# A change to a kernel

A Trainium2 kernel in Tile for eight cores. Each change is traced through the code before it is run; then its result is given, and at the end why.

## The inputs

From the reference program:

~~~python
kernel_name = 'mk_prb_d1_jaxref_r8_8b841f'
~~~

The reference program's inputs, by name, type and shape, before any split over the cores:

~~~text
L0_attn_x: bfloat16 [4, 1024, 128]
L0_attn_W_in: bfloat16 [128, 128]
L0_attn_Kx: bfloat16 [64, 1, 3]
L0_attn_Kz: bfloat16 [64, 1, 3]
L0_attn_W_xproj: bfloat16 [24, 64]
L0_attn_W_dt: bfloat16 [64, 8]
L0_attn_b_dt: bfloat16 [64]
L0_attn_A_log: bfloat16 [64, 8]
L0_attn_D: bfloat16 [64]
L0_attn_W_out: bfloat16 [128, 128]
L0_ffn_w12: bfloat16 [8, 512, 128]
L0_ffn_w3: bfloat16 [8, 128, 256]
L0_ffn_gate_w: bfloat16 [8, 128]
~~~

## The kernel

This version passes the check below.

~~~python
import ml_dtypes
import numpy as np
import concourse.bass as bass
from concourse import mybir
A = mybir.ActivationFunctionType
OP = mybir.AluOpType
BF = mybir.dt.bfloat16
F32 = mybir.dt.float32
ALL = ("core_a", "core_b", "hbm")
LNEXP = "natural_log_exp_and_others"
SILU = "silu_and_others"
def input_shard_spec():
    return {
        "L0_attn_x": (("core_a", "core_b"), None, None),
        "L0_attn_W_dt": ("hbm", None),
        "L0_attn_b_dt": ("hbm",),
        "L0_attn_A_log": ("hbm", None),
        "L0_ffn_w12": (ALL, None, None),
        "L0_ffn_w3": (ALL, None, None),
    }
def _consts():
    c = np.zeros((128, 128 + 64 + 256 + 256), np.float32)
    c[:, :128] = np.eye(128)
    for k in range(2):
        for p in range(128):
            c[p, 128 + 32 * k + 16 * k + p // 8] = -1.0
        for h in range(2):
            for ch in range(16):
                c[32 * h + 16 * k + ch, 192 + 128 * k + 8 * ch:192 + 128 * k + 8 * ch + 8] = 1.0
    c[:, 576:] = 1.0
    for h in range(2):
        for s in range(8):
            c[32 * h + s, 448 + s:576:8] = 1.0
    return c.astype(ml_dtypes.bfloat16)
ON_POOL = (0, 1, 2, 3, 4, 5)
LAG = 3
Y0, Y1, YO = 3, 6, 11
def kernel(tc, ins, outs):
    nc = tc.nc
    E = mybir.EngineType
    x = ins["L0_attn_x"]
    out = outs[0]
    cscratch = nc.dram_tensor("cscratch", [64, 512], BF)
    cdram = nc.inline_tensor(_consts(), name="consts")
    with (
        tc.sbuf_pool(name="sb", bufs=1) as sb,
        tc.psum_pool(name="ps", bufs=1) as ps,
        tc.manual_schedule(engines={E.PE, E.Activation, E.DVE, E.Pool, E.SP}),
    ):
        def T(shape, dt, name):
            return sb.tile(shape, dt, name=name)
        def P(tag, shape, dt, name):
            return ps.tile(shape, dt, name=name, tag=tag, bufs={"m": 1, "h1": 2, "h2": 3, "po": 2}[tag])
        X = T([128, 4, 2, 128], BF, "X")
        Xo = T([128, 2, 2, 128], BF, "Xo")
        w12n = T([128, 2, 2, 128], BF, "w12n")
        w3n = T([128, 256], BF, "w3n")
        cst = T([128, 704], BF, "cst")
        win = T([128, 128], BF, "win")
        kk = T([128, 3], BF, "kk")
        wx0 = T([24, 64], BF, "wx0")
        al = T([128, 2], BF, "al")
        bdt = T([64, 1], BF, "bdt")
        wdtn = T([32, 8], BF, "wdtn")
        won = T([128, 128], BF, "won")
        dcb = T([128, 1], BF, "dcb")
        gwn = T([8, 128], BF, "gwn")
        ident = cst[:, :128]
        def xsrc(h):
            return x[0, 512 * h:512 * h + 512, :].rearrange("(b p j) d -> p b j d", p=128, j=2)
        nc.sync.dma_start(out=X[:, 0:2], in_=xsrc(0))
        nc.scalar.dma_start(out=X[:, 2:4], in_=xsrc(1))
        nc.sync.dma_start(out=w12n[:], in_=ins["L0_ffn_w12"][0].rearrange("(g p j) d -> p g j d", g=2, j=2))
        nc.scalar.dma_start(out=cst[:], in_=cdram[:])
        nc.sync.dma_start(out=w3n[:], in_=ins["L0_ffn_w3"][0])
        nc.scalar.dma_start(out=win[:], in_=ins["L0_attn_W_in"][:, :])
        nc.gpsimd.dma_start(out=kk[0:64, :], in_=ins["L0_attn_Kx"][:, 0, :])
        nc.gpsimd.dma_start(out=kk[64:128, :], in_=ins["L0_attn_Kz"][:, 0, :])
        nc.scalar.dma_start(out=wx0[:], in_=ins["L0_attn_W_xproj"][:, :])
        nc.gpsimd.dma_start(out=al[:], in_=ins["L0_attn_A_log"][:, :].flatten().rearrange("(k p) -> p k", k=2))
        nc.gpsimd.dma_start(out=gwn[:], in_=ins["L0_ffn_gate_w"][:, :])
        nc.gpsimd.dma_start(out=wdtn[:], in_=ins["L0_attn_W_dt"][:, :])
        pid = nc.partition_id(engines=[E.SP, E.DVE])
        half = pid % 2
        nc.sync.dma_start(
            out=Xo[:],
            in_=x[0, bass.ds(half * 512, 512), :].rearrange("(b p j) d -> p b j d", p=128, j=2),
        )
        nc.sync.dma_start(out=won[:], in_=ins["L0_attn_W_out"][:, :])
        nc.gpsimd.memset(dcb[:], 1.0)
        for h in range(2):
            nc.gpsimd.dma_start(out=bdt[32 * h:32 * h + 32, :], in_=ins["L0_attn_b_dt"][:].unsqueeze(1))
        nc.gpsimd.dma_start(out=dcb[0:64, :], in_=ins["L0_attn_D"][:].unsqueeze(1))
        nc.scalar.preload_act_table_set(LNEXP)
        eps = T([128, 1], F32, "eps")
        nc.vector.memset(eps[:], 1e-5)
        xnT = T([128, 1026], BF, "xnT")
        nc.vector.memset(xnT[:, 0:1], 0.0)
        nc.vector.memset(xnT[:, 1025:1026], 0.0)
        wall = T([128, 8, 768], BF, "wall")
        ysend = T([32, 1024], BF, "ysend")
        yall = T([32, 2, 8, 512], BF, "yall")
        res = [T([128, 256], BF, f"res{b}") for b in range(2)]
        rall = [T([128, 8, 256], BF, f"rall{b}") for b in range(2)]
        with tc.collective(replica_groups=[list(range(8))],
                           shared_outs=[wall[:], yall[:], rall[0][:], rall[1][:]], sems=5) as cc:
            s_w, s_y0, s_y1, s_0, s_1 = cc.sems
            pe1 = P("po", [128, 6, 128], BF, "pe1")
            for g in range(2):
                for j in range(2):
                    nc.tensor.transpose(pe1[:, 2 * g + j, :], w12n[:, g, j, :], ident)
            for j in range(2):
                nc.tensor.transpose(pe1[:, 4 + j, :], w3n[:, j::2], ident)
            st = T([128, 8, 6], F32, "st")
            rstd = T([128, 8], F32, "rstd")
            nb = T([128, 8], F32, "nb")
            m2 = T([128, 8], F32, "m2")
            d1 = T([128, 8], F32, "d1")
            q1 = T([128, 8], F32, "q1")
            lv = T([128, 8], F32, "lv")
            xn = T([128, 8, 128], BF, "xn")
            Xv = X[:].rearrange("p b j d -> p (b j) d")
            for i in range(8):
                nc.vector.bn_stats(st[:, i, :], Xv[:, i, :])
            nc.vector.tensor_tensor(d1[:], st[:, :, 1], st[:, :, 4], op=OP.subtract)
            nc.vector.tensor_tensor(q1[:], st[:, :, 2], st[:, :, 5], op=OP.add)
            nc.vector.tensor_tensor(d1[:], d1[:], d1[:], op=OP.mult)
            nc.vector.scalar_tensor_tensor(q1[:], d1[:], 32.0, q1[:], op0=OP.mult, op1=OP.add)
            nc.vector.tensor_tensor(m2[:], st[:, :, 1], st[:, :, 4], op=OP.add)
            a_abs = T([128, 2], F32, "a_abs")
            nc.scalar.activation(a_abs[:], al[:], A.Abs)
            a_e = T([128, 2], F32, "a_e")
            nc.scalar.activation(a_e[:], a_abs[:], A.Exp, scale=-1.0)
            a_l = T([128, 2], F32, "a_l")
            nc.scalar.activation(a_l[:], a_e[:], A.Ln, bias=1.0)
            nc.scalar.activation(lv[:], q1[:], A.Ln, scale=1.0 / 128, bias=eps[:])
            nc.scalar.activation(rstd[:], lv[:], A.Exp, scale=-0.5)
            wsend = T([128, 768], BF, "wsend")
            nc.scalar.activation(wsend[:], pe1[:].rearrange("p a b -> p (a b)"), A.Copy)
            inc = cc.remote_dma_broadcast_einops(wall[:], wsend[:], remote_sem=s_w, repeat="R p f -> S p R f")
            cc.wait_inc(s_w, inc, acquire=[wall[:]])
            nc.scalar.preload_act_table_set(SILU)
            wxr = T([24, 2, 2, 32], BF, "wxr")
            nc.vector.tensor_copy(wxr[:, :, 0, :], wx0[:, bass.ds(half * 32, 32)].unsqueeze(1).to_broadcast([24, 2, 32]))
            nc.vector.tensor_copy(wxr[:, :, 1, :], wx0[:, bass.ds(32 - half * 32, 32)].unsqueeze(1).to_broadcast([24, 2, 32]))
            pxw = P("m", [128, 24], BF, "pxw")
            nc.tensor.transpose(pxw[:], wxr[:].rearrange("r a b c -> r (a b c)"), cst[0:24, 0:24])
            pdt = P("h2", [8, 32], BF, "pdt")
            nc.tensor.transpose(pdt[:], wdtn[:], cst[0:32, 0:32])
            pgw = P("h2", [128, 8], BF, "pgw")
            nc.tensor.transpose(pgw[:], gwn[:], cst[0:8, 0:8])
            kf = T([128, 3], F32, "kf")
            nc.vector.tensor_copy(kf[:], kk[:])
            wk = T([128, 3, 128], BF, "wk")
            for k in range(3):
                nc.vector.tensor_scalar(wk[:, k, :], win[:], kf[:, k:k + 1], None, op0=OP.mult)
            nc.vector.scalar_tensor_tensor(nb[:], m2[:], -0.5, rstd[:], op0=OP.mult, op1=OP.mult)
            pw = P("po", [128, 3, 128], BF, "pw")
            for k in range(3):
                nc.tensor.transpose(pw[:, k, :], wk[:, k, :], ident)
            pr = P("h2", [128, 4, 128], BF, "pr")
            for i in range(4):
                nc.tensor.transpose(pr[:, i, :], Xo[:, i // 2, i % 2, :], ident)
            px = [P("h1", [128, 4, 128], BF, f"px{h}") for h in range(2)]
            wkR = T([128, 3, 64], BF, "wkR")
            wkT = T([128, 3, 128], BF, "wkT")
            def norm(eng, i):
                eng.tensor_scalar(xn[:, i, :], Xv[:, i, :], rstd[:, i:i + 1], nb[:, i:i + 1], op0=OP.mult, op1=OP.add)
            for i in (3, 7):
                norm(nc.gpsimd, i)
            for i in (0, 1, 2):
                norm(nc.vector, i)
            gwT = T([128, 8], BF, "gwT")
            nc.vector.tensor_copy(gwT[:], pgw[:])
            nc.vector.tensor_copy(wkR[:, :, 0:32], pw[:, :, bass.ds(half * 32, 32)])
            for i in (4, 5, 6):
                norm(nc.vector, i)
            nc.vector.tensor_copy(wkR[:, :, 32:64], pw[:, :, bass.ds(32 - half * 32, 32)])
            for i in range(8):
                nc.tensor.transpose(px[i // 4][:, i % 4, :], xn[:, i, :], ident)
            def xnT_out(h):
                return xnT[:, 1 + 512 * h:513 + 512 * h].rearrange("q (b p j) -> q b j p", b=2, j=2)
            nc.scalar.activation(xnT_out(0), px[0][:].rearrange("q (b j) p -> q b j p", b=2), A.Copy)
            xr = T([128, 4, 128], BF, "xr")
            nc.scalar.activation(xr[:], pr[:], A.Copy)
            nc.vector.tensor_copy(xnT_out(1), px[1][:].rearrange("q (b j) p -> q b j p", b=2))
            nc.scalar.activation(wkT[:], pw[:], A.Copy)
            wdtT = T([8, 32], BF, "wdtT")
            nc.vector.tensor_copy(wdtT[:], pdt[:])
            wbc = T([128, 2, 16], BF, "wbc")
            nc.vector.tensor_copy(wbc[:], pxw[:, 8:24].unsqueeze(1).to_broadcast([128, 2, 16]))
            bdf = T([64, 1], F32, "bdf")
            nc.gpsimd.tensor_copy(bdf[:], bdt[:])
            dcf = T([128, 1], F32, "dcf")
            nc.gpsimd.tensor_copy(dcf[:], dcb[:])
            pg = P("h2", [128, 5, 8], F32, "pg")
            nc.tensor.matmul(pg[:, 4, :], lhsT=cst[:, 576:704], rhs=gwT[:], start=True, stop=False, skip_group_check=True)
            for i in range(4):
                nc.tensor.matmul(pg[:, i, :], lhsT=xr[:, i, :], rhs=gwT[:], start=False, stop=(i == 3), skip_group_check=True)
            rsto = T([128, 4], F32, "rsto")
            nc.vector.tensor_copy(rsto[:], rstd[:, bass.ds(half * 4, 4)])
            mo = T([128, 4], F32, "mo")
            nc.vector.tensor_copy(mo[:], m2[:, bass.ds(half * 4, 4)])
            cor = T([128, 4, 8], F32, "cor")
            nc.vector.tensor_tensor(cor[:], pg[:, 4:5, :].to_broadcast([128, 4, 8]), mo[:].unsqueeze(2).to_broadcast([128, 4, 8]), op=OP.mult)
            sc = T([128, 4, 8], F32, "sc")
            nc.vector.scalar_tensor_tensor(sc[:], cor[:], -0.5, pg[:, 0:4, :], op0=OP.mult, op1=OP.add)
            top = T([128, 4, 8], F32, "top")
            for i in range(4):
                nc.vector.max(top[:, i, :], sc[:, i, :])
            mid = T([128, 4], F32, "mid")
            nc.vector.tensor_tensor(mid[:], top[:, :, 0], top[:, :, 1], op=OP.add)
            mk = T([128, 4, 8], F32, "mk")
            nc.vector.tensor_tensor(mk[:], sc[:], top[:, :, 1:2].to_broadcast([128, 4, 8]), op=OP.is_ge)
            th = T([128, 4, 8], F32, "th")
            nc.vector.scalar_tensor_tensor(th[:], mid[:].unsqueeze(2).to_broadcast([128, 4, 8]), -0.5, sc[:],
                                           op0=OP.mult, op1=OP.add)
            nc.vector.tensor_tensor(th[:], th[:], rsto[:].unsqueeze(2).to_broadcast([128, 4, 8]), op=OP.mult)
            pc = P("h1", [128, 512], F32, "pc")
            for h in range(2):
                for k in range(3):
                    nc.tensor.matmul(pc[64 * h:64 * h + 64, :], lhsT=wkR[:, k, :], rhs=xnT[:, 512 * h + k:512 * h + k + 512],
                                     start=(k == 0), stop=(k == 2))
            xb = T([128, 512], BF, "xb")
            nc.scalar.activation(xb[:], pc[:], A.Silu)
            xe = T([128, 2, 1024], BF, "xe")
            for h in range(2):
                for k in range(2):
                    nc.sync.dma_start(
                        out=xe[:, k, 512 * h:512 * h + 512],
                        in_=xb[64 * h + 16 * k:64 * h + 16 * k + 16, :].unsqueeze(1).to_broadcast([16, 8, 512]))
            pmd = P("m", [128, 32], F32, "pmd")
            nc.tensor.matmul(pmd[:], lhsT=wxr[0:8].rearrange("r a b c -> r (a b c)"), rhs=wdtT[:], start=True, stop=True)
            wdt = T([128, 32], BF, "wdt")
            nc.vector.tensor_copy(wdt[:], pmd[:])
            nc.scalar.activation(th[:], th[:], A.Tanh)
            gt = T([128, 4, 8], BF, "gt")
            nc.vector.scalar_tensor_tensor(gt[:], th[:], 1.0, mk[:], op0=OP.add, op1=OP.mult)
            pbc = P("po", [64, 512], F32, "pbc")
            for h in range(2):
                nc.tensor.matmul(pbc[32 * h:32 * h + 32, :], lhsT=wbc[64 * h:64 * h + 64].rearrange("q r n -> q (r n)"),
                                 rhs=xb[64 * h:64 * h + 64, :], start=True, stop=True)
            pgt = P("h1", [8, 4, 128], BF, "pgt")
            for i in range(4):
                nc.tensor.transpose(pgt[:, i, :], gt[:, i, :], ident)
            pd = P("po", [64, 512], F32, "pd")
            for h in range(2):
                nc.tensor.matmul(pd[32 * h:32 * h + 32, :], lhsT=wdt[64 * h:64 * h + 64, :], rhs=xb[64 * h:64 * h + 64, :],
                                 start=True, stop=True)
            bct = T([64, 512], BF, "bct")
            nc.scalar.activation(bct[:], pbc[:], A.Tanh)
            nc.sync.dma_start(out=cscratch[:, :], in_=bct[:])
            gtT = T([8, 512], BF, "gtT")
            nc.vector.tensor_scalar(gtT[:], pgt[:].rearrange("e i p -> e (i p)"), 0.5, None, op0=OP.mult)
            gbc = T([128, 8, 512], BF, "gbc")
            for e in range(8):
                (nc.gpsimd, nc.sync)[e % 2].dma_start(out=gbc[:, e, :], in_=gtT[e:e + 1, :].unsqueeze(1).to_broadcast([1, 128, 512]))
            ce = T([128, 1024], BF, "ce")
            for h in range(2):
                nc.sync.dma_start(
                    out=ce[:, 512 * h:512 * h + 512],
                    in_=cscratch[32 * h + 8:32 * h + 16, :].unsqueeze(0).to_broadcast([16, 8, 512]))
            xnTo = T([128, 514], BF, "xnTo")
            nc.vector.tensor_copy(xnTo[:], xnT[:, bass.ds(half * 512, 514)])
            xF = T([128, 2, 2, 128], BF, "xF")
            nc.vector.tensor_copy(xF[:], xnTo[:, 1:513].rearrange("q (b p j) -> q b j p", b=2, j=2))
            peb = [P("h2", [128, 512], F32, f"peb{h}") for h in range(2)]
            for h in range(2):
                nc.tensor.matmul(peb[h][:], lhsT=cst[32 * h:32 * h + 32, 448:576], rhs=bct[32 * h:32 * h + 32, :], start=True, stop=True)
            nc.scalar.preload_act_table_set(LNEXP)
            na = T([128, 2], F32, "na")
            nc.vector.scalar_tensor_tensor(na[:], al[:], 0.0, a_l[:], op0=OP.max, op1=OP.add)
            nc.vector.tensor_scalar(na[:], na[:], 1e-4, -1.0, op0=OP.add, op1=OP.mult)
            pwo = P("h1", [128, 128], BF, "pwo")
            nc.tensor.transpose(pwo[:], won[:], ident)
            pwy = P("m", [32, 2, 128], BF, "pwy")
            for h in range(2):
                nc.tensor.transpose(pwy[:, h, :], won[:, 32 * h:32 * h + 32], ident)
            q = T([128, 2, 1024], BF, "q")
            dec = T([128, 2, 1024], F32, "dec")
            u = T([128, 2, 1024], BF, "u")
            drv = T([128, 2, 1024], F32, "drv")
            ss = T([128, 2, 1024], BF, "ss")
            xg = T([128, 8, 512], BF, "xg")
            xFf = xF[:].rearrange("q b j p -> q (b j p)")
            steps = [(0, 0), (1, 0), (0, 1), (1, 1)]
            for k, h in steps[:2]:
                s = slice(512 * h, 512 * h + 512)
                nc.vector.tensor_tensor(u[:, k, s], peb[h][:], xe[:, k, s], op=OP.mult)
            et = T([64, 512], F32, "et")
            nc.scalar.activation(et[:], pd[:], A.Exp, bias=bdf[:])
            nc.vector.tensor_scalar(et[:], et[:], float(np.expm1(1e-4)), float(np.expm1(1.0)), op0=OP.max, op1=OP.min)
            woD = T([128, 128], BF, "woD")
            nc.scalar.activation(woD[:], pwo[:], A.Copy, scale=dcf[:])
            woY = T([32, 2, 128], BF, "woY")
            nc.scalar.activation(woY[:], pwy[:], A.Copy)
            delta = T([64, 512], BF, "delta")
            nc.scalar.activation(delta[:], et[:], A.Ln, bias=1.0)
            for k, h in steps[2:]:
                s = slice(512 * h, 512 * h + 512)
                nc.vector.tensor_tensor(u[:, k, s], peb[h][:], xe[:, k, s], op=OP.mult)
            for k, h in steps:
                s = slice(512 * h, 512 * h + 512)
                pq = P(("h1", "h2")[h], [128, 512], F32, "pq")
                nc.tensor.matmul(pq[:], lhsT=cst[32 * h:32 * h + 32, 192 + 128 * k:320 + 128 * k],
                                 rhs=delta[32 * h:32 * h + 32, :], start=True, stop=True)
                nc.scalar.activation(dec[:, k, s], pq[:], A.Exp, scale=na[:, k:k + 1])
            nc.scalar.preload_act_table_set(SILU)
            pz = P("m", [128, 512], F32, "pz")
            for k in range(3):
                nc.tensor.matmul(pz[:], lhsT=wkT[:, k, :], rhs=xnTo[:, k:k + 512], start=(k == 0), stop=(k == 2))
            xz = T([128, 512], BF, "xz")
            nc.scalar.activation(xz[:], pz[:], A.Silu)
            def gate(e, eng):
                eng.tensor_tensor(xg[:, e, :], xFf, gbc[:, e, :], op=OP.mult)
            gi = 0
            for e in (0, 2, 4):
                gate(e, nc.gpsimd)
            for h in range(2):
                s = slice(512 * h, 512 * h + 512)
                def clamp(k):
                    nc.vector.tensor_scalar(dec[:, k, s], dec[:, k, s], 1e-4, None, op0=OP.max)
                def drive(k):
                    nc.vector.scalar_tensor_tensor(drv[:, k, s], dec[:, k, s], 1.0, u[:, k, s], op0=OP.subtract, op1=OP.mult)
                def scan(k):
                    init = 0.0 if h == 0 else ss[:, k, 511:512]
                    nc.vector.tensor_tensor_scan(ss[:, k, s], dec[:, k, s], drv[:, k, s], init, op0=OP.mult, op1=OP.add)
                def outm(k):
                    nc.vector.tensor_tensor(q[:, k, s], ss[:, k, s], ce[:, s], op=OP.mult)
                clamp(0)
                drive(0)
                clamp(1)
                scan(0)
                drive(1)
                if h == 0:
                    gate(1, nc.vector)
                scan(1)
                outm(0)
                if h == 0:
                    gate(3, nc.vector)
                    gate(5, nc.vector)
                else:
                    gate(6, nc.vector)
                    gate(7, nc.vector)
                outm(1)
            def send_y(h):
                py = P("m", [32, 512], F32, "py")
                for k in range(2):
                    nc.tensor.matmul(py[:], lhsT=cst[:, 128 + 32 * k:160 + 32 * k], rhs=q[:, k, 512 * h:512 * h + 512],
                                     start=(k == 0), stop=(k == 1))
                nc.scalar.activation(ysend[:, 512 * h:512 * h + 512], py[:], A.Copy)
                sem = (s_y0, s_y1)[h]
                inc = cc.remote_dma_broadcast_einops(yall[:, h], ysend[:, 512 * h:512 * h + 512], remote_sem=sem,
                                                     repeat="R c t -> S c R t")
                cc.wait_inc(sem, inc, acquire=[yall[:, h]])
            po = [P("po", [128, 2, 128], F32, f"po{b}") for b in range(2)]
            def start_po():
                for b in range(2):
                    nc.tensor.matmul(po[b][:].rearrange("p a d -> p (a d)"), lhsT=ident, rhs=Xo[:, b].rearrange("p j d -> p (j d)"),
                                     start=True, stop=False, skip_group_check=True)
                    for j in range(2):
                        nc.tensor.matmul(po[b][:, j, :], lhsT=xz[:, 256 * b + j:256 * b + 256:2], rhs=woD[:], start=False, stop=False,
                                         skip_group_check=True)
            yo = T([32, 2, 512], BF, "yo")
            def get_y():
                yf = yall[:].rearrange("c h r t -> c (h r t)")
                for h in range(2):
                    nc.vector.tensor_copy(yo[:, h, :], yf[:, bass.ds(half * 4096 + (pid // 2) * 1024 + h * 512, 512)])
            def add_y(b):
                for j in range(2):
                    for h in range(2):
                        nc.tensor.matmul(po[b][:, j, :], lhsT=yo[:, h, 256 * b + j:256 * b + 256:2], rhs=woY[:, h, :],
                                         start=False, stop=(j == 1 and h == 1), skip_group_check=True)
                nc.scalar.activation(res[b][:], po[b][:].rearrange("p a d -> p (a d)"), A.Copy)
                sem = (s_0, s_1)[b]
                inc = cc.remote_dma_broadcast_einops(rall[b][:], res[b][:], remote_sem=sem, repeat="R p f -> S p R f")
                cc.wait_inc(sem, inc, acquire=[rall[b][:]])
                ov = out[:, :, :].rearrange("g (h b p j) d -> b p (g h) (j d)", h=2, b=2, j=2)
                nc.sync.dma_start(out=ov[b], in_=rall[b][:])
            units = [(b, e) for b in range(2) for e in range(8)]
            hids, sl1s = {}, {}
            def up1(i):
                b, e = units[i]
                h1 = P("h1", [128, 2, 256], F32, "h1")
                for c in range(2):
                    nc.tensor.matmul(h1[:, c, :], lhsT=wall[:, e, 128 * c:128 * c + 128],
                                     rhs=xF[:, b].rearrange("q j p -> q (j p)"), start=(c == 0), stop=(c == 1), skip_group_check=True)
                sl1s[i] = sb.tile([128, 2, 256], BF, name="sl1", tag="sl1", bufs=10)
                nc.scalar.activation(sl1s[i][:], h1[:], A.Silu)
            def up2(i):
                b, e = units[i]
                h2 = P("h2", [128, 2, 256], F32, "h2")
                for c in range(2):
                    nc.tensor.matmul(h2[:, c, :], lhsT=wall[:, e, 256 + 128 * c:384 + 128 * c],
                                     rhs=xg[:, e, 256 * b:256 * b + 256], start=(c == 0), stop=(c == 1), skip_group_check=True)
                hid = sb.tile([128, 2, 256], BF, name="hid", tag="hid", bufs=10)
                hids[i] = hid
                if i in ON_POOL:
                    h2s = sb.tile([128, 2, 256], BF, name="h2s", tag="h2s", bufs=6)
                    nc.scalar.activation(h2s[:], h2[:], A.Copy)
                    nc.gpsimd.tensor_tensor(hid[:], h2s[:], sl1s[i][:], op=OP.mult)
                else:
                    nc.vector.tensor_tensor(hid[:], h2[:], sl1s[i][:], op=OP.mult)
            def down(i):
                b, e = units[i]
                for j in range(2):
                    for c in range(2):
                        nc.tensor.matmul(po[b][:, j, :], lhsT=hids[i][:, c, 128 * j:128 * j + 128],
                                         rhs=wall[:, e, 512 + 128 * c:640 + 128 * c], start=False, stop=False, skip_group_check=True)
            up1(0)
            up1(1)
            for i in range(16):
                up2(i)
                if i + 2 < 16:
                    up1(i + 2)
                if i == LAG - 1:
                    start_po()
                if i >= LAG:
                    down(i - LAG)
                if i == Y0:
                    send_y(0)
                if i == Y1:
                    send_y(1)
                if i == YO:
                    get_y()
                    add_y(0)
            for i in range(16 - LAG, 16):
                down(i)
            add_y(1)
~~~

## The check

Each version is built for the chip and then run in the instruction-level simulator with its race detector on. The run must end, and the outputs must be finite and agree with the reference within bounds. A version can fail by a data race, a semaphore race, a deadlock, NaN or inf, wrong values, a read of memory that it has not written, or a refusal by the build. The simulator fills memory that was never written with NaN and refuses most reads of bytes that still belong to an earlier tile. Tile gives a tile its slot at its first write; tiles of one tag take their slots in the order in which the code first writes them, while other ready work may be reordered; a deadlock over slots is found when the kernel is built.

## Change 1, to the kernel above

~~~diff
--- before.py
+++ after.py
@@ -2,6 +2,8 @@
 import numpy as np
 import concourse.bass as bass
 from concourse import mybir
+from concourse.libnrt import PhysicalAddress
+from concourse.replica_groups import get_dma_mask_from_physical, logical_to_physical_core_id
 A = mybir.ActivationFunctionType
 OP = mybir.AluOpType
 BF = mybir.dt.bfloat16
@@ -18,6 +20,10 @@
         "L0_ffn_w12": (ALL, None, None),
         "L0_ffn_w3": (ALL, None, None),
     }
+def _phys(arm, rank):
+    return logical_to_physical_core_id(arm.logical - arm.logical % 8 + rank)
+def _mask(arm, src, dst):
+    return get_dma_mask_from_physical(_phys(arm, src), _phys(arm, dst))
 def _consts():
     c = np.zeros((128, 128 + 64 + 256 + 256), np.float32)
     c[:, :128] = np.eye(128)
@@ -373,10 +379,15 @@
                                          start=False, stop=(j == 1 and h == 1), skip_group_check=True)
                 nc.scalar.activation(res[b][:], po[b][:].rearrange("p a d -> p (a d)"), A.Copy)
                 sem = (s_0, s_1)[b]
-                inc = cc.remote_dma_broadcast_einops(rall[b][:], res[b][:], remote_sem=sem, repeat="R p f -> S p R f")
-                cc.wait_inc(sem, inc, acquire=[rall[b][:]])
                 ov = out[:, :, :].rearrange("g (h b p j) d -> b p (g h) (j d)", h=2, b=2, j=2)
-                nc.sync.dma_start(out=ov[b], in_=rall[b][:])
+                for arm in tc.SwitchCoreId([E.Pool, E.SP], n=128):
+                    r = arm.logical % 8
+                    dst = PhysicalAddress.from_phys(_phys(arm, 0), node_id=arm.node_id_4)
+                    cc.remote_dma(rall[b][:, r, :], res[b][:], remote_sem=sem, pid=dst.pnc, routing_id=dst.rid,
+                                  dma_engine_mask=_mask(arm, r, 0))
+                    if r == 0:
+                        cc.wait_inc(sem, sum(_mask(arm, k, 0).bit_count() for k in range(8)), acquire=[rall[b][:]])
+                        nc.sync.dma_start(out=ov[b], in_=rall[b][:])
             units = [(b, e) for b in range(2) for e in range(8)]
             hids, sl1s = {}, {}
             def up1(i):
~~~

### Trace

1. The diff, hunk by hunk.
 - Imports: `PhysicalAddress`, `get_dma_mask_from_physical` and `logical_to_physical_core_id`.
 - Helpers: `_phys(arm, rank)` maps a rank of this group of eight to a physical core. `_mask(arm, src, dst)` gives an engine mask for one source and destination pair.
 - `add_y`: the broadcast of `res[b]` into every core's `rall[b]` becomes one `cc.remote_dma` per core into rank 0's `rall[b][:, r, :]`. The wait on `s_0` or `s_1` and the store of `out` move under `if r == 0`. No PSUM bank, pool tag or tile shape changes.

2. Helper arithmetic. For `arm.logical` = 0, `arm.logical - arm.logical % 8 + rank` is 0 + rank. For 13 it is 13 - 5 + rank = 8 + rank, so rank 0 is logical core 8. For 127 it is 120 + rank. Every arm names the first core of its own group, in line with `replica_groups=[list(range(8))]` for the group at 0. With `n=128` the Python body runs 128 times per call of `add_y`, 256 times in all, and each core takes the arm of its own id.

3. Shapes. `rall[b]` is [128, 8, 256] BF, so `rall[b][:, r, :]` is [128, 256], 512 bytes per partition at byte 512 * r. `res[b]` is [128, 256] BF. Source and destination agree at r = 0, 3 and 7 (bytes 0, 1536, 3584 of 4096). The old einops string `"R p f -> S p R f"` put rank R at the same place, so the layout that the store reads is unchanged. Both operands are SBUF and of equal dtype, so no cast is asked of the DMA.

4. Do the eight writes cover all that the store reads, without overlap? Rank r writes only column block r of rank 0's tile, for r = 0 to 7, and rank 0's own arm also issues its DMA before the `if`. All 8 * 512 = 4096 bytes per partition have a writer. The blocks are disjoint, so no two remote writes touch the same bytes.

5. Semaphore value. The old wait used the `inc` that the broadcast returned. The new one is `sum(_mask(arm, k, 0).bit_count() for k in range(8))`. The Trainium skill's DMA page states that each participating engine's last descriptor posts a strongly ordered +1 to the semaphore, and that only the full count means all data landed. A sum of one unit per mask bit over eight senders is therefore the full count if `cc.remote_dma` puts one increment on each engine of its mask. Sender k passes `_mask(arm, k, 0)` from its own arm and receiver 0 sums the same expression, so the two sides agree by construction. The body of `cc.remote_dma` is not printed; no printed line contradicts the count.

6. Could two transfers share a semaphore and satisfy one wait with the other's increments? `sem = (s_0, s_1)[b]` gives b = 0 and b = 1 different semaphores, and `s_w`, `s_y0`, `s_y1` are separate. Each of `s_0`, `s_1` is waited on once, for the total of all senders, so a partial arrival does not pass it. Cores 1 to 7 get no increments on these two and have no wait on them. Hence no wait on those cores can hang for want of increments.

7. Does the order on the engines introduce a cycle? The switch names `E.Pool` and `E.SP`. At i = `YO` = 11, Pool has already had its last `gpsimd.tensor_tensor`, since `ON_POOL` ends at 5, and its gates 0, 2, 4 came earlier still. After `add_y(0)` the only remaining switch is that of `add_y(1)`. SP has no printed loads left either: the `xe`, `ce` and `gbc` transfers were queued earlier. On core 0 SP waits for all eight senders. Each sender needs its own `res[0]`, fed by `po[0]`, `yo` and `wall`. None of those needs core 0's store, so the wait chain has no cycle.

8. Is `po[0]` complete at `add_y(0)`? At i = 11, `down(11 - 3)` = `down(8)` has run, so units 0 to 7, all of b = 0, are accumulated. `get_y()` precedes `add_y(0)`. `add_y(1)` follows downs 13 to 15. Nothing here moves.

9. Overwriting of `res[b]` while it is sent: `res` holds two separate tiles, each written once by the ScalarE `activation` in `add_y`. No later line writes either, so a source in flight is not disturbed. The ScalarE write before the send is an ordinary tracked dependency of `cc.remote_dma` on its source operand.

10. Is the destination on rank 0 safe when a fast sender arrives early? `rall[0][:]` and `rall[1][:]` are in `shared_outs`, unchanged. No other line reads or writes them before the wait, whose `acquire=[rall[b][:]]` precedes the `sync.dma_start` on core 0. The semaphore total from step 5 orders all eight blocks before the read.

11. What happens to `out` on ranks 1 to 7? The only store is `nc.sync.dma_start(out=ov[b], in_=rall[b][:])`, now inside `if r == 0`. On the other seven cores `out` has no writer at all. On rank 0, `ov[0]` and `ov[1]` together cover g = 4, h = 2, b = 2, p = 128, j = 2, that is 4 * 1024 rows, the whole tensor. If the check compares each core's `out`, seven of them hold NaN. The printed lines do not say from which core the result is taken; the spec covers inputs only. This is the open point.

12. New calls against the hardware rules: a remote DMA from SBUF to SBUF is already the transport of the broadcast, and neither PSUM nor a transpose is involved. The only hazard that the Trainium skill gives for remote writes beside crossbar transposes does not apply, since all transposes here are TensorE's.

13. Weighing. Layout, coverage, count, ordering and engine order close on printed lines. The riskiest new access is the store on rank 0 reading eight remotely written blocks; `cc.wait_inc(sem, sum(...), acquire=[rall[b][:]])` closes it. The remaining danger is the unwritten `out` on ranks 1 to 7, which would turn up as NaN if those copies are compared. The whole result does exist on rank 0. The forecast is a narrow pass, with NaN as the likeliest failure.

Verdict before the run: it passes the check (chance of passing: 56 in 100).

### Result

The version passed the check.

## Why change 1 passed

A near version read memory that it had not written, or went out of bounds:

~~~text
concourse.bass_interp.WorkerFailure: Worker process crashed during simulation: 2 (exit code 1), 3 (exit code 1), 4 (exit code 1), 5 (exit code 1), 6 (exit code 1), 7 (exit code 1), 8 (exit code 1)
Worker 2 raised RuntimeError: Attempt to read data for sbuf tensor rall0_149 (id: 27) accessed memory that's uninitialized
(The other workers' errors are in this exception's `raised`, and on stderr.)
~~~

From that version to this one:

~~~diff
--- before.py
+++ after.py
@@ -380,5 +380,6 @@
                 nc.scalar.activation(res[b][:], po[b][:].rearrange("p a d -> p (a d)"), A.Copy)
                 sem = (s_0, s_1)[b]
-                for arm in tc.SwitchCoreId([E.Pool], n=128):
+                ov = out[:, :, :].rearrange("g (h b p j) d -> b p (g h) (j d)", h=2, b=2, j=2)
+                for arm in tc.SwitchCoreId([E.Pool, E.SP], n=128):
                     r = arm.logical % 8
                     dst = PhysicalAddress.from_phys(_phys(arm, 0), node_id=arm.node_id_4)
@@ -387,6 +388,5 @@
                     if r == 0:
                         cc.wait_inc(sem, sum(_mask(arm, k, 0).bit_count() for k in range(8)), acquire=[rall[b][:]])
-                ov = out[:, :, :].rearrange("g (h b p j) d -> b p (g h) (j d)", h=2, b=2, j=2)
-                nc.sync.dma_start(out=ov[b], in_=rall[b][:])
+                        nc.sync.dma_start(out=ov[b], in_=rall[b][:])
             units = [(b, e) for b in range(2) for e in range(8)]
             hids, sl1s = {}, {}
~~~

The easiest place to break was the read of `rall[b]` on the cores that receive nothing. After the change all eight senders push into rank 0's `rall[b][:, r, :]`, so on ranks 1 to 7 no byte of `rall` is ever written. The line that keeps this right is the placement of `nc.sync.dma_start(out=ov[b], in_=rall[b][:])` inside `if r == 0`, with `E.SP` added to the switch so that SP takes the arm too.

In the near version the switch named only `E.Pool` and that store stood after the loop, so every core ran it. Its message says that worker 2 read `rall0_149`, uninitialized, and workers 2 to 8 crashed while worker 1 is not listed. That fits seven cores without a writer and one, likely rank 0, with all eight blocks.

On rank 0 the store is a later read of the buffer named in `acquire=[rall[b][:]]`, inside the arm that announces the count, so it waits for that arm's total, the sum of mask bits over all eight senders. The pass also shows that `out` left unwritten on ranks 1 to 7 does not fail this check.

On a chip. No chip run of this version is shown, and a pass in the simulator leaves that open.

The trace in hindsight. The forecast was right. Steps 4, 5, 10 and 11 decided it: coverage on rank 0, the summed count, the acquired buffer, and the store confined to `if r == 0`. Step 7 holds in "On core 0 SP waits for all eight senders": `cc.wait_inc` holds no engine by itself, but the store that SP issues reads `rall[b]` and so waits for the count. Its finding of no cycle stands. Step 6 is false in "Cores 1 to 7 get no increments on these two and have no wait on them": the join of the switch pads the arms that announce less up to the largest total, and the end of the kernel waits for every announced count. Its conclusion that no wait on those cores hangs stands. Step 5 rested on the unprinted body of `cc.remote_dma`; the pass supports the count. Step 11 and the weighing rested on a guess about which cores' `out` is compared; the result settles that ranks 1 to 7 do no harm here. The trace did not name the read of unwritten `rall` that the arm prevents.

To carry over. When a broadcast becomes a gather to one core, check that every read of the landing buffer, including the final store, runs only on the core that receives, and that the switch lists the engine that issues that read.
